# A change to a kernel

A Trainium2 kernel in Tile for eight cores. Each change is traced through the code before it is run; then its result is given, and at the end why.

## The kernel

This version passes the check below.

~~~python
import math
import concourse.bass as bass
from concourse import mybir
from concourse.libnrt import (
    PhysicalAddress,
    get_dma_mask_from_physical,
    logical_to_physical_core_id,
)
BF = mybir.dt.bfloat16
F32 = mybir.dt.float32
ALU = mybir.AluOpType
ACT = mybir.ActivationFunctionType
AX = mybir.AxisListType
ENG = mybir.EngineType
NB = 4
NWARM = 8
C = 128
L = 1024
KC = 8
EPS = 1e-5
def input_shard_spec():
    eight = ("core_a", "core_b", "hbm")
    return {"x": (eight, None, None), "ctx_4096": (eight, None, None)}
def kernel(tc, ins, outs):
    nc = tc.nc
    out = outs[0]
    x_d, y_d = ins["x"], ins["ctx_4096"]
    i0 = lambda n: ins["L0_xattn_" + n]
    i1 = lambda n: ins["L1_xattn_" + n]
    col = lambda ap: ap[:].unsqueeze(1)
    from contextlib import ExitStack
    with ExitStack() as es:
        cst = es.enter_context(tc.tile_pool(name="cst", bufs=1))
        wts = es.enter_context(tc.tile_pool(name="wts", bufs=1))
        big = es.enter_context(tc.tile_pool(name="big", bufs=1))
        wk2 = es.enter_context(tc.tile_pool(name="wk2", bufs=2))
        rcv = es.enter_context(tc.tile_pool(name="rcv", bufs=1))
        drm = es.enter_context(tc.tile_pool(name="drm", bufs=1, space=bass.MemoryType.DRAM))
        psS = es.enter_context(tc.tile_pool(name="psS", bufs=2, space=bass.MemoryType.PSUM))
        psP = es.enter_context(tc.tile_pool(name="psP", bufs=2, space=bass.MemoryType.PSUM))
        psM = es.enter_context(tc.tile_pool(name="psM", bufs=2, space=bass.MemoryType.PSUM))
        kp = lambda ap: ap[:, :].rearrange("(k p) n -> p k n", p=128)
        SC0 = 1.0 / math.sqrt(128.0)
        SC1 = 1.0 / math.sqrt(32.0)
        warm = cst.tile([128, 512], BF, name="warm")
        nc.vector.memset(warm[:], 0.0)
        wrm1 = cst.tile([128, 1], F32, name="wrm1")
        nc.scalar.activation(out=wrm1[:], in_=warm[:, 0:1], func=ACT.Exp)
        idb = cst.tile([128, 128], BF, name="idb")
        nc.gpsimd.memset(idb[:], 0.0)
        nc.gpsimd.affine_select(out=idb[:], in_=idb[:], compare_op=ALU.not_equal, fill=1.0,
                                base=0, pattern=[[-1, 128]], channel_multiplier=1)
        pw = psP.tile([128, 512], F32, name="pw", tag="p")
        for i in range(NWARM):
            nc.tensor.matmul(pw[:], lhsT=warm[:, 0:128], rhs=warm[:], start=True, stop=True)
        y = [big.tile([C, L], BF, name=f"y{b}") for b in range(NB)]
        x = [big.tile([C, L], BF, name=f"x{b}") for b in range(NB)]
        for b in range(NB):
            nc.sync.dma_start(out=y[b][:], in_=y_d[b, :, :])
        w0 = {}
        for n in ("Wk", "Wq", "Wo", "Wv"):
            w0[n] = cst.tile([C, C], BF, name="l0" + n)
            nc.scalar.dma_start(out=w0[n][:], in_=i0(n)[:, :])
        wk = wts.tile([128, KC, 256], BF, name="wk")
        wv = wts.tile([128, KC, 256], BF, name="wv")
        for b in range(NB):
            nc.sync.dma_start(out=x[b][:], in_=x_d[b, :, :])
        nc.sync.dma_start(out=wk[:], in_=kp(i1("Wk")))
        nc.sync.dma_start(out=wv[:], in_=kp(i1("Wv")))
        bk4 = cst.tile([4, C], BF, name="bk4")
        bq36 = cst.tile([36, C], BF, name="bq36")
        vb = cst.tile([C, 1], BF, name="vb")
        vbo = cst.tile([C, 1], BF, name="vbo")
        vgw = cst.tile([C, 1], BF, name="vgw")
        vgb = cst.tile([C, 1], BF, name="vgb")
        gwB = cst.tile([C, C], BF, name="gwB")
        nc.gpsimd.dma_start(out=bk4[:], in_=i0("bk")[:].unsqueeze(0).to_broadcast([4, C]))
        nc.gpsimd.dma_start(out=bq36[32:36, :], in_=i0("bq")[:].unsqueeze(0).to_broadcast([4, C]))
        msk = cst.tile([128, 8, 16], BF, name="msk")
        nc.gpsimd.memset(msk[:], 0.0)
        nc.gpsimd.affine_select(out=msk[:], in_=msk[:], compare_op=ALU.is_ge, fill=-1e30,
                                base=0, pattern=[[-16, 8], [0, 16]], channel_multiplier=1)
        nc.gpsimd.affine_select(out=msk[:], in_=msk[:], compare_op=ALU.is_ge, fill=-1e30,
                                base=15, pattern=[[16, 8], [0, 16]], channel_multiplier=-1)
        akv = cst.tile([128, KC, 32], BF, name="akv")
        aq = cst.tile([128, KC, 32], BF, name="aq")
        ao = cst.tile([128, KC, 32], BF, name="ao")
        bkv = cst.tile([128, 512], BF, name="bkv")
        bq = cst.tile([128, 1024], BF, name="bq")
        bo = cst.tile([128, 1024], BF, name="bo")
        yT = big.tile([128, KC, NB, 132], BF, name="yT")
        xT = big.tile([128, KC, NB, 132], BF, name="xT", tag="xT")
        S36 = cst.tile([128, 64], F32, name="S36")
        l36 = cst.tile([36, 128], F32, name="l36")
        r36 = cst.tile([36, NB, 128], F32, name="r36")
        Lc = cst.tile([1, 36], BF, name="Lc")
        nhalf = cst.tile([128, NB], F32, name="nhalf")
        onesN = cst.tile([128, 128], F32, name="onesN")
        negB = cst.tile([128, 128], BF, name="negB")
        sel = cst.tile([128, 8, 128], BF, name="sel")
        v = big.tile([128, NB, 8, 33], BF, name="v")
        nm = [cst.tile([128, 4, 32], BF, name=f"nm{i}") for i in range(2)]
        nc.vector.memset(yT[:, :, :, 128:129], 1.0)
        nc.vector.memset(bkv[0:32, :], 0.0)
        nc.vector.memset(S36[:], 0.0)
        nc.vector.memset(l36[:], 0.0)
        nc.vector.memset(r36[:], 0.0)
        nc.vector.memset(Lc[:], float(L))
        nc.vector.memset(xT[:, :, :, 128:129], 1.0)
        nc.vector.memset(onesN[:], 1.0 / (C * L))
        nc.vector.memset(negB[:], -1.0)
        nc.vector.memset(nhalf[:], -0.5)
        nc.vector.memset(aq[:], 0.0)
        nc.vector.memset(bq[0:32, :], 0.0)
        nc.vector.memset(ao[:], 0.0)
        nc.vector.memset(bo[0:32, :], 0.0)
        nc.vector.memset(v[:, :, :, 32:33], 1.0)
        for i in range(2):
            nc.vector.memset(nm[i][:], 0.0)
        nc.gpsimd.dma_start(out=akv[:, :, 0:16], in_=kp(i1("Ak")))
        nc.gpsimd.dma_start(out=akv[:, :, 16:32], in_=kp(i1("Av")))
        nc.gpsimd.dma_start(out=bkv[0:16, 0:256], in_=i1("Bk")[:, :])
        nc.gpsimd.dma_start(out=bkv[16:32, 256:512], in_=i1("Bv")[:, :])
        nc.gpsimd.dma_start(out=vb[:], in_=col(i0("bv")))
        nc.gpsimd.dma_start(out=vbo[:], in_=col(i0("bo")))
        nc.gpsimd.dma_start(out=vgw[:], in_=col(i0("gn_w")))
        nc.gpsimd.dma_start(out=vgb[:], in_=col(i0("gn_b")))
        nc.gpsimd.dma_start(out=gwB[:], in_=i0("gn_w")[:].unsqueeze(0).to_broadcast([C, C]))
        nc.gpsimd.dma_start(out=aq[:, :, 0:16], in_=kp(i1("Aq")))
        nc.gpsimd.dma_start(out=bq[0:16, :], in_=i1("Bq")[:, :])
        nc.gpsimd.dma_start(out=ao[:, :, 0:16], in_=kp(i1("Ao")))
        nc.gpsimd.dma_start(out=bo[0:16, :], in_=i1("Bo")[:, :])
        wq = [wts.tile([128, 2, 1024], BF, name=f"wq{h}") for h in range(4)]
        wo = [wts.tile([128, 2, 1024], BF, name=f"wo{h}") for h in range(4)]
        ld = lambda t, n, h: nc.sync.dma_start(
            out=t[h][:], in_=i1(n)[256 * h : 256 * h + 256, :].rearrange("(k p) n -> p k n", p=128))
        for h in range(4):
            ld(wq, "Wq", h)
        wT = cst.tile([128, 3, 128], BF, name="wT")
        wqkf = cst.tile([128, 256], F32, name="wqkf")
        cg = cst.tile([128, NB], F32, name="cg")
        vgw32 = cst.tile([128, 1], F32, name="vgw32")
        vgb32 = cst.tile([128, 1], F32, name="vgb32")
        gbD = cst.tile([128, 128], BF, name="gbD")
        d4 = lambda p0: idb[p0 : p0 + 4, p0 : p0 + 4].unsqueeze(2).to_broadcast([4, 4, 128])
        def l0_weights():
            ptw = psM.tile([128, 3, 128], BF, name="ptw", tag="m")
            for i, n in enumerate(("Wq", "Wk", "Wo")):
                nc.tensor.transpose(ptw[:, i, :], w0[n][:], idb[:])
            nc.scalar.copy(out=wT[:], in_=ptw[:])
            nc.scalar.copy(out=wqkf[:], in_=ptw[:, 0:2, :])
            nc.vector.tensor_tensor(out=r36[0:4, :, :], in0=bk4[:].unsqueeze(1).to_broadcast([4, 4, 128]),
                                    in1=d4(0), op=ALU.mult)
            nc.vector.tensor_copy(out=l36[32:36, :], in_=bq36[32:36, :])
        def flip(src, dst, b):
            pt = psM.tile([128, KC, 128], BF, name="pt", tag="m")
            for k in range(KC):
                nc.tensor.transpose(pt[:, k, :], src[b][:, 128 * k : 128 * k + 128], idb[:])
            nc.vector.tensor_copy(out=dst[:, :, b, 0:128], in_=pt[:])
        def gram(src, pg, b):
            for k in range(KC):
                nc.tensor.matmul(pg[:, b // 2, 132 * (b % 2) : 132 * (b % 2) + 129], lhsT=src[:, k, b, 0:128],
                                 rhs=src[:, k, b, 0:129], start=(k == 0), stop=(k == KC - 1))
        def parts(pg):
            w = pg[:, :, 0:264].rearrange("p i (j n) -> p i j n", n=132)
            return w[:, :, :, 0:128], w[:, :, :, 128:129]
        four = lambda t: t[:].rearrange("p (i j) n -> p i j n", i=2)
        pg = psS.tile([128, 2, 512], F32, name="pg", tag="s")
        for b in range(NB):
            flip(y, yT, b)
            if b == 1:
                l0_weights()
            gram(yT, pg, b)
        pgG, pgS = parts(pg)
        nc.vector.tensor_copy(
            out=S36[:].rearrange("p (r c) -> p r c", c=32)[:, :, 0:4].rearrange("p r (i j) -> p r i j", i=2),
            in_=pgS.squeeze(3).unsqueeze(1).to_broadcast([128, 2, 2, 2]))
        g = cst.tile([128, NB, 128], BF, name="g")
        nc.scalar.copy(out=four(g), in_=pgG)
        pr = psM.tile([128, 256], F32, name="pr", tag="m")
        nc.tensor.matmul(pr[0:36, :], lhsT=S36[:, 0:36], rhs=wqkf[:], start=True, stop=False)
        nc.tensor.matmul(pr[0:36, 128:256], lhsT=Lc[:], rhs=bk4[0:1, :], start=False, stop=True)
        p1 = psM.tile([128, NB, 128], F32, name="p1", tag="m")
        for b in range(NB):
            nc.tensor.matmul(p1[:, b, :], lhsT=g[:, b, :], rhs=wT[:, 1, :], start=True, stop=True)
        nc.vector.scalar_tensor_tensor(out=r36[32:36, :, :], in0=pr[32:36, 128:256].unsqueeze(1).to_broadcast([4, 4, 128]),
                                       scalar=SC0, in1=d4(32), op0=ALU.mult, op1=ALU.mult)
        nc.vector.tensor_scalar(out=l36[0:4, :], in0=pr[0:4, 0:128], scalar1=SC0, scalar2=None, op0=ALU.mult)
        t1 = cst.tile([128, NB, 128], BF, name="t1")
        nc.scalar.mul(out=t1[:], in_=p1[:], mul=SC0)
        pgx = psS.tile([128, 2, 512], F32, name="pgx", tag="s")
        for b in range(NB):
            flip(x, xT, b)
            gram(xT, pgx, b)
        pxG, pxS = parts(pgx)
        gx = cst.tile([128, NB, 128], F32, name="gx")
        nc.scalar.copy(out=four(gx), in_=pxG)
        sx = cst.tile([128, NB], F32, name="sx")
        nc.vector.tensor_copy(out=sx[:].rearrange("p (i j) -> p i j", i=2), in_=pxS.squeeze(3))
        rep = lambda t: t.unsqueeze(1).to_broadcast([128, NB, 128])
        ps = psM.tile([128, NB, 128], F32, name="ps", tag="m")
        nc.tensor.matmul(ps[:], lhsT=idb[:], rhs=rep(msk[:].rearrange("p a b -> p (a b)")), start=True, stop=False)
        nc.tensor.matmul(ps[:], lhsT=l36[:], rhs=r36[:], start=False, stop=False)
        nc.tensor.matmul(ps[:], lhsT=wT[:, 0, :], rhs=t1[:], start=False, stop=True)
        nm0 = cst.tile([128, NB], F32, name="nmx")
        nc.vector.tensor_reduce(out=nm0[:], in_=ps[:], axis=AX.X, op=ALU.max, negate=True)
        a_e = cst.tile([128, NB, 128], F32, name="a_e")
        a_s = cst.tile([128, NB], F32, name="a_s")
        for b in range(NB):
            nc.scalar.activation(out=a_e[:, b, :], in_=ps[:, b, :], func=ACT.Exp, bias=nm0[:, b : b + 1],
                                 accum_out=a_s[:, b : b + 1])
        a_r = cst.tile([128, NB], F32, name="a_r")
        nc.vector.reciprocal(out=a_r[:], in_=a_s[:])
        a_n = cst.tile([128, NB, 128], BF, name="a_n")
        nc.vector.tensor_tensor(out=a_n[:], in0=a_e[:], in1=a_r[:].unsqueeze(2).to_broadcast([128, NB, 128]), op=ALU.mult)
        pb = psM.tile([128, NB, 128], F32, name="pb", tag="m")
        for b in range(NB):
            nc.tensor.matmul(pb[:, b, :], lhsT=a_n[:, b, :], rhs=wT[:, 2, :], start=True, stop=True)
        b1 = cst.tile([128, NB, 128], BF, name="b1")
        nc.scalar.copy(out=b1[:], in_=pb[:])
        pm = psM.tile([128, NB, 128], F32, name="pm", tag="m")
        nc.tensor.matmul(pm[:], lhsT=idb[:], rhs=rep(idb[:]), start=True, stop=False)
        nc.tensor.matmul(pm[:], lhsT=w0["Wv"][:], rhs=b1[:], start=False, stop=True)
        m32 = cst.tile([128, NB, 128], F32, name="m32")
        nc.scalar.copy(out=m32[:], in_=pm[:])
        pcv = psM.tile([128, NB], F32, name="pcv", tag="m")
        for b in range(NB):
            nc.tensor.matmul(pcv[:, b : b + 1], lhsT=b1[:, b, :], rhs=vb[:], start=True, stop=True)
        cv2 = cst.tile([128, NB], F32, name="cv2")
        nc.vector.tensor_tensor(out=cv2[:], in0=pcv[:], in1=vbo[:].to_broadcast([128, NB]), op=ALU.add)
        pu0 = psM.tile([128, NB], F32, name="pu0", tag="m")
        for b in range(NB):
            nc.tensor.matmul(pu0[:, b : b + 1], lhsT=m32[:, b, :], rhs=sx[:, b : b + 1], start=True, stop=True)
        pz = psM.tile([128, NB, 128], F32, name="pz", tag="m")
        for b in range(NB):
            nc.tensor.matmul(pz[:, b, :], lhsT=gx[:, b, :], rhs=m32[:, b, :], start=True, stop=True)
        st = cst.tile([128, 2, NB], F32, name="st")
        sc = cst.tile([128, 2, NB], F32, name="sc")
        wv2 = cst.tile([128, NB], F32, name="wv2")
        zj = cst.tile([128, NB, 128], BF, name="zj")
        nc.vector.tensor_scalar(out=sc[:, 0, :], in0=cv2[:], scalar1=float(L), scalar2=None, op0=ALU.mult)
        nc.vector.tensor_copy(out=st[:, 0, :], in_=pu0[:])
        nc.vector.scalar_tensor_tensor(out=wv2[:], in0=st[:, 0, :], scalar=2.0, in1=sc[:, 0, :], op0=ALU.mult, op1=ALU.add)
        nc.vector.tensor_tensor(out=sc[:, 1, :], in0=wv2[:], in1=cv2[:], op=ALU.mult)
        for b in range(NB):
            nc.vector.scalar_tensor_tensor(out=zj[:, b, :], in0=pz[:, b, :], scalar=1.0, in1=m32[:, b, :],
                                           op0=ALU.mult, op1=ALU.mult, accum_out=st[:, 1, b : b + 1])
        pn = psM.tile([128, 2, NB], F32, name="pn0", tag="m")
        nc.tensor.matmul(pn[:], lhsT=onesN[:], rhs=sc[:], start=True, stop=False)
        nc.tensor.matmul(pn[:], lhsT=onesN[:], rhs=st[:], start=False, stop=True)
        mv = cst.tile([128, 2, NB], F32, name="mv")
        nc.vector.tensor_copy(out=mv[:], in_=pn[:])
        m2 = cst.tile([128, NB], F32, name="m2")
        nc.vector.tensor_tensor(out=m2[:], in0=mv[:, 0, :], in1=mv[:, 0, :], op=ALU.mult)
        ve = cst.tile([128, NB], F32, name="ve")
        nc.vector.scalar_tensor_tensor(out=ve[:], in0=mv[:, 1, :], scalar=EPS, in1=m2[:], op0=ALU.add, op1=ALU.subtract)
        rs = cst.tile([128, NB], F32, name="rs")
        nc.gpsimd.tensor_tensor(out=rs[:], in0=ve[:], in1=nhalf[:], op=ALU.pow)
        mg = cst.tile([128, NB, 128], F32, name="mg")
        nc.vector.tensor_tensor(out=mg[:], in0=m32[:], in1=rep(gwB[:]), op=ALU.mult)
        nc.vector.tensor_copy(out=vgw32[:], in_=vgw[:])
        nc.vector.tensor_copy(out=vgb32[:], in_=vgb[:])
        nc.vector.tensor_tensor(out=cg[:], in0=cv2[:], in1=vgw[:].to_broadcast([128, NB]), op=ALU.mult)
        nc.vector.tensor_scalar(out=gbD[:], in0=idb[:], scalar1=vgb32[:], scalar2=None, op0=ALU.mult)
        tt = cst.tile([128, NB], F32, name="tt")
        nc.vector.scalar_tensor_tensor(out=tt[:], in0=mv[:, 0, :], scalar=vgw32[:], in1=cg[:], op0=ALU.mult, op1=ALU.subtract)
        dr = cst.tile([128, NB], F32, name="dr")
        nc.vector.tensor_tensor(out=dr[:], in0=tt[:], in1=rs[:], op=ALU.mult)
        wp = cst.tile([128, NB, 128], BF, name="wp")
        dg = cst.tile([128, NB, 128], BF, name="dg")
        for b in range(NB):
            if b < 2:
                nc.vector.tensor_scalar(out=wp[:, b, :], in0=mg[:, b, :], scalar1=rs[:, b : b + 1], scalar2=None, op0=ALU.mult)
            else:
                nc.scalar.activation(out=wp[:, b, :], in_=mg[:, b, :], func=ACT.Identity, scale=rs[:, b : b + 1])
            nc.vector.scalar_tensor_tensor(out=dg[:, b, :], in0=idb[:], scalar=dr[:, b : b + 1], in1=gbD[:],
                                           op0=ALU.mult, op1=ALU.subtract)
        gbc = cst.tile([128, NB], F32, name="gbc")
        nc.vector.tensor_tensor(out=gbc[:], in0=vgb32[:].to_broadcast([128, NB]), in1=dr[:], op=ALU.subtract)
        x1T = big.tile([128, KC, NB, 128], BF, name="x1T", tag="xT")
        for b in range(NB):
            for h in range(2):
                po = (psP, psM)[h].tile([128, 4, 128], F32, name=f"po{h}", tag="pm"[h])
                for k in range(4):
                    kk = 4 * h + k
                    nc.tensor.matmul(po[:, k, :], lhsT=x[b][:, 128 * kk : 128 * kk + 128], rhs=wp[:, b, :],
                                     start=(k == 0), stop=False)
                nc.tensor.matmul(po[:], lhsT=negB[:], rhs=rep(dg[:, b, :]), start=False, stop=True)
                (nc.scalar.copy, nc.vector.tensor_copy)[h](out=x1T[:, 4 * h : 4 * h + 4, b, :], in_=po[:])
        for s in range(1, 4):
            nc.vector.tensor_copy(out=bkv[32 * s : 32 * s + 32, :], in_=bkv[0:32, :])
        kTr = big.tile([128, 2, NB * C], BF, name="kTr")
        kT = big.tile([128, 8, NB * C], BF, name="kT")
        kd = drm.tile([128, 2, NB * C], BF, name="kd")
        pu = psP.tile([128, 512], F32, name="pu", tag="p")
        for k in range(KC):
            s = k % 4
            nc.tensor.matmul(pu[32 * s : 32 * s + 32, :], lhsT=akv[:, k, :], rhs=yT[:, k, :, 0:128],
                             start=(k < 4), stop=(k >= 4))
        ukv = cst.tile([128, 512], BF, name="ukv")
        nc.scalar.mul(out=ukv[:], in_=pu[:], mul=2.0)
        for hh in range(2):
            pk = psP.tile([128, 512], F32, name="pk", tag="p")
            for k in range(KC):
                nc.tensor.matmul(pk[:], lhsT=wk[:, k, 128 * hh : 128 * hh + 128], rhs=yT[:, k, :, 0:128],
                                 start=(k == 0), stop=False)
            nc.tensor.matmul(pk[:], lhsT=bkv[:, 128 * hh : 128 * hh + 128], rhs=ukv[:], start=False, stop=True)
            nc.scalar.copy(out=kTr[:, hh, :], in_=pk[:])
            nc.sync.dma_start(out=kd[:, hh, :], in_=kTr[:, hh, :])
            for s in range(4):
                nc.sync.dma_start(out=kT[32 * s : 32 * s + 32, 4 * hh : 4 * hh + 4, :],
                                  in_=kd[:, hh, :].rearrange("(g d) t -> d g t", d=32))
        for h in range(4):
            ld(wo, "Wo", h)
        for b in range(NB):
            pv = psP.tile([128, 512], F32, name="pv", tag="p")
            for k in range(KC):
                nc.tensor.matmul(pv[:, 0:256], lhsT=yT[:, k, b, 0:128], rhs=wv[:, k, :],
                                 start=(k == 0), stop=False)
            nc.tensor.matmul(pv[:, 0:256], lhsT=ukv[:, 128 * b : 128 * b + 128], rhs=bkv[:, 256:512],
                             start=False, stop=True)
            nc.vector.tensor_copy(out=v[:, b, :, 0:32], in_=pv[:, 0:256].rearrange("p (g d) -> p g d", g=8))
        for s in range(4):
            if s:
                nc.gpsimd.tensor_copy(out=bq[32 * s : 32 * s + 32, :], in_=bq[0:32, :])
            nc.gpsimd.tensor_copy(
                out=sel[32 * s : 32 * s + 32, :, :],
                in_=idb[32 * s : 32 * s + 32, 32 * s : 32 * s + 8].unsqueeze(2).to_broadcast([32, 8, 128]),
            )
        for s in range(1, 4):
            nc.gpsimd.tensor_copy(out=bo[32 * s : 32 * s + 32, :], in_=bo[0:32, :])
        qT = [[wk2.tile([128, 4, 2 * C], BF, name=f"qT{hh}") for hh in range(2)] for _ in range(2)]
        def q_proj(pr_):
            xs = lambda k: x1T[:, k, 2 * pr_ : 2 * pr_ + 2, :]
            pu = psP.tile([128, 512], F32, name="puq", tag="p")
            for k in range(KC):
                s = k % 4
                nc.tensor.matmul(pu[32 * s : 32 * s + 32, 0:256], lhsT=aq[:, k, :], rhs=xs(k),
                                 start=(k < 4), stop=(k >= 4))
            uq = wk2.tile([128, 256], BF, name="uq")
            nc.scalar.mul(out=uq[:], in_=pu[:, 0:256], mul=2.0)
            for hh in range(2):
                for j in range(4):
                    ns = slice(128 * (4 * hh + j), 128 * (4 * hh + j) + 128)
                    pq = psP.tile([128, 512], F32, name="pq", tag="p")
                    for k in range(KC):
                        nc.tensor.matmul(pq[:, 0:256], lhsT=wq[k // 2][:, k % 2, ns], rhs=xs(k),
                                         start=(k == 0), stop=False)
                    nc.tensor.matmul(pq[:, 0:256], lhsT=bq[:, ns], rhs=uq[:], start=False, stop=True)
                    nc.scalar.copy(out=qT[pr_][hh][:, j, :], in_=pq[:, 0:256])
        recv = [rcv.tile([128, 7, w], BF, name=f"recv{i}") for i, w in enumerate((1024, 1024, 1024, 512, 512))]
        ob = [big.tile([128, 1024], BF, name=f"ob{b}") for b in range(NB)]
        ctxT = {}
        nmTs, cxs = {}, {}
        def nat(b, hh, half):
            pr_, bo_ = b // 2, 128 * (b % 2)
            ts = slice(128 * b, 128 * b + 128)
            pn = psS.tile([128, 2, 4, 128], F32, name="pn", tag="s")
            for j in range(4):
                for s in range(2):
                    pp = slice(32 * (2 * half + s), 32 * (2 * half + s) + 32)
                    nc.tensor.matmul(pn[:, s, j, :], lhsT=qT[pr_][hh][pp, j, bo_ : bo_ + 128],
                                     rhs=kT[pp, 4 * hh + j, ts], start=True, stop=True)
            nc.vector.tensor_reduce(out=nm[b % 2][:, 2 * half : 2 * half + 2, 4 * hh : 4 * hh + 4], in_=pn[:],
                                    axis=AX.X, op=ALU.max, negate=True)
        def nat_end(b):
            pt = psM.tile([128, 128], BF, name="pnt", tag="m")
            nc.tensor.transpose(pt[:], nm[b % 2][:].rearrange("p a b -> p (a b)"), idb[:])
            nmTs[b] = wk2.tile([128, 128], BF, name="nmT")
            nc.vector.tensor_copy(out=nmTs[b][:], in_=pt[:])
            cxs[b] = wk2.tile([128, 8, 4, 32], BF, name="cx")
        def sct(b, hh, half):
            pr_, bo_ = b // 2, 128 * (b % 2)
            ts = slice(128 * b, 128 * b + 128)
            pst = psS.tile([128, 2, 4, 128], F32, name="pst", tag="s")
            for j in range(4):
                for s in range(2):
                    pp = slice(32 * (2 * half + s), 32 * (2 * half + s) + 32)
                    nc.tensor.matmul(pst[:, s, j, :], lhsT=kT[pp, 4 * hh + j, ts],
                                     rhs=qT[pr_][hh][pp, j, bo_ : bo_ + 128], start=(j == 0), stop=False)
            for j in range(4):
                for s in range(2):
                    pp = slice(32 * (2 * half + s), 32 * (2 * half + s) + 32)
                    nc.tensor.matmul(pst[:, s, j, :], lhsT=sel[pp, 4 * hh + j, :], rhs=nmTs[b][pp, :],
                                     start=False, stop=(j == 3))
            pT = wk2.tile([128, 2, 4, 128], BF, name="pT", bufs=3)
            nc.scalar.activation(out=pT[:], in_=pst[:], func=ACT.Exp, scale=SC1)
            pc = psM.tile([128, 4, 2, 33], F32, name="pc", tag="m")
            for s in range(2):
                for j in range(4):
                    nc.tensor.matmul(pc[:, j, s, :], lhsT=pT[:, s, j, :], rhs=v[:, b, 4 * hh + j, :],
                                     start=True, stop=True)
            rc = wk2.tile([128, 4, 2, 1], F32, name="rc")
            nc.vector.reciprocal(out=rc[:], in_=pc[:, :, :, 32:33])
            nc.vector.tensor_tensor(out=cxs[b][:, 4 * hh : 4 * hh + 4, 2 * half : 2 * half + 2, :],
                                    in0=pc[:, :, :, 0:32],
                                    in1=rc[:].to_broadcast([128, 4, 2, 32]), op=ALU.mult)
        def sct_end(b):
            pt2 = psM.tile([128, KC, 128], BF, name="pt2", tag="m")
            cxf = cxs[b][:].rearrange("p c s d -> p (c s d)")
            for k in range(KC):
                nc.tensor.transpose(pt2[:, k, :], cxf[:, 128 * k : 128 * k + 128], idb[:])
            ctxT[b] = wk2.tile([128, KC, 128], BF, name="ctxT")
            nc.vector.tensor_copy(out=ctxT[b][:], in_=pt2[:])
        TILES = [(hh, half) for hh in range(2) for half in range(2)]
        def attn(b):
            nat_end(b)
            for t in TILES:
                sct(b, *t)
                if b + 1 < NB:
                    nat(b + 1, *t)
            sct_end(b)
        SW = 512
        def o_proj(b, cc):
            ct = ctxT[b]
            pu = psM.tile([128, 128], F32, name="puo", tag="m")
            for k in range(KC):
                s = k % 4
                nc.tensor.matmul(pu[32 * s : 32 * s + 32, :], lhsT=ao[:, k, :], rhs=ct[:, k, :],
                                 start=(k < 4), stop=(k >= 4))
            uo = wk2.tile([128, 128], BF, name="uo")
            nc.scalar.mul(out=uo[:], in_=pu[:], mul=2.0)
            for h in range(2):
                hs = slice(512 * h, 512 * h + 512)
                pf = psP.tile([128, 512], F32, name="pf", tag="p")
                nc.tensor.matmul(pf[:], lhsT=wp[:, b, :], rhs=x[b][:, hs], start=True, stop=False)
                for k in range(KC):
                    nc.tensor.matmul(pf[:], lhsT=ct[:, k, :], rhs=wo[k // 2][:, k % 2, hs], start=False, stop=False)
                nc.tensor.matmul(pf[:], lhsT=uo[:], rhs=bo[:, hs], start=False, stop=True)
                nc.scalar.activation(out=ob[b][:, hs], in_=pf[:], func=ACT.Identity, bias=gbc[:, b : b + 1])
                if b == NB - 1:
                    send(b, hs, 3 + h, cc)
            if b < NB - 1:
                send(b, slice(0, 1024), b, cc)
        def send(b, hs, i, cc):
            nc.scalar.dma_start(out=out[b, :, hs], in_=ob[b][:, hs])
            rv = recv[i]
            for arm in tc.SwitchCoreId([ENG.Pool], n=SW):
                me = arm.logical % 8
                root = logical_to_physical_core_id(arm.logical - me, arm.node_id_4, trn_type="TRN2")
                if me == 0:
                    inc = sum(
                        bin(get_dma_mask_from_physical(
                            logical_to_physical_core_id(arm.logical + r, arm.node_id_4, trn_type="TRN2"), root)).count("1")
                        for r in range(1, 8))
                    if i == 0:
                        cc.wait_entry_barrier(synchronizes=[rv[:]])
                    cc.wait_inc(cc.sems[i], inc, acquire=[rv[:]])
                else:
                    pa = PhysicalAddress.from_phys(root, node_id=arm.node_id_4)
                    cc.remote_dma(rv[:, me - 1, :], ob[b][:, hs], remote_sem=cc.sems[i],
                                  pid=pa.pnc, routing_id=pa.rid,
                                  dma_engine_mask=get_dma_mask_from_physical(arm.pa.phys, root))
            for arm in tc.SwitchCoreId([ENG.SP], n=SW):
                if arm.logical % 8 == 0:
                    nc.sync.dma_start(
                        out=out[:, :, :].rearrange("(r b) p h -> b p r h", b=NB)[b][:, 1:8, hs],
                        in_=rv[:])
        with tc.collective(replica_groups=[list(range(8))], shared_outs=[t[:] for t in recv], sems=len(recv)) as cc:
            q_proj(0)
            for t in TILES:
                nat(0, *t)
            attn(0)
            q_proj(1)
            attn(1)
            o_proj(0, cc)
            attn(2)
            o_proj(1, cc)
            attn(3)
            o_proj(2, cc)
            o_proj(3, cc)
~~~

## The check

Each version is built for the chip and then run in the instruction-level simulator with its race detector on. The run must end, and the outputs must be finite and agree with the reference within bounds. A version can fail by a data race, a semaphore race, a deadlock, NaN or inf, wrong values, a read of memory that it has not written, or a refusal by the build. The simulator fills memory that was never written with NaN and refuses most reads of bytes that still belong to an earlier tile. Tile gives a tile its slot at its first write; tiles of one tag take their slots in the order in which the code first writes them, while other ready work may be reordered; a deadlock over slots is found when the kernel is built. The race detector takes semaphore waits and drains, with what follows from them, as order. Queue order serves between TensorE's matmuls and transposes, except in the row-tile case below; on another engine it does not order a compute instruction's write after an earlier compute instruction's read, whatever the distance. It also counts as data races, when nothing orders them, two engines on one PSUM bank and 32-partition quadrant, reads included; two matmuls from different row tiles of one tiling mode into one bank and quadrant; and two Pool instructions in which different Q7 cores both read or both write the same 16 partitions, the cores being counted from each operand's start partition. A wait on an engine's compute instruction covers its earlier compute instructions. Most reads of SBUF or PSUM bytes last written under another tensor's name are refused, padding included.

## Change 1, to the kernel above

~~~diff
--- before.py
+++ after.py
@@ -61,6 +61,9 @@
         for n in ("Wk", "Wq", "Wo", "Wv"):
             w0[n] = cst.tile([C, C], BF, name="l0" + n)
             nc.scalar.dma_start(out=w0[n][:], in_=i0(n)[:, :])
+        akv = cst.tile([128, KC, 32], BF, name="akv")
+        nc.scalar.dma_start(out=akv[:, :, 0:16], in_=kp(i1("Ak")))
+        nc.scalar.dma_start(out=akv[:, :, 16:32], in_=kp(i1("Av")))
         wk = wts.tile([128, KC, 256], BF, name="wk")
         wv = wts.tile([128, KC, 256], BF, name="wv")
         for b in range(NB):
@@ -71,8 +74,8 @@
         bq36 = cst.tile([36, C], BF, name="bq36")
         vb = cst.tile([C, 1], BF, name="vb")
         vbo = cst.tile([C, 1], BF, name="vbo")
-        vgw = cst.tile([C, 1], BF, name="vgw")
-        vgb = cst.tile([C, 1], BF, name="vgb")
+        vgw32 = cst.tile([C, 1], F32, name="vgw32")
+        vgb32 = cst.tile([C, 1], F32, name="vgb32")
         gwB = cst.tile([C, C], BF, name="gwB")
         nc.gpsimd.dma_start(out=bk4[:], in_=i0("bk")[:].unsqueeze(0).to_broadcast([4, C]))
         nc.gpsimd.dma_start(out=bq36[32:36, :], in_=i0("bq")[:].unsqueeze(0).to_broadcast([4, C]))
@@ -82,7 +85,6 @@
                                 base=0, pattern=[[-16, 8], [0, 16]], channel_multiplier=1)
         nc.gpsimd.affine_select(out=msk[:], in_=msk[:], compare_op=ALU.is_ge, fill=-1e30,
                                 base=15, pattern=[[16, 8], [0, 16]], channel_multiplier=-1)
-        akv = cst.tile([128, KC, 32], BF, name="akv")
         aq = cst.tile([128, KC, 32], BF, name="aq")
         ao = cst.tile([128, KC, 32], BF, name="ao")
         bkv = cst.tile([128, 512], BF, name="bkv")
@@ -117,15 +119,13 @@
         nc.vector.memset(v[:, :, :, 32:33], 1.0)
         for i in range(2):
             nc.vector.memset(nm[i][:], 0.0)
-        nc.gpsimd.dma_start(out=akv[:, :, 0:16], in_=kp(i1("Ak")))
-        nc.gpsimd.dma_start(out=akv[:, :, 16:32], in_=kp(i1("Av")))
+        nc.gpsimd.dma_start(out=vb[:], in_=col(i0("bv")))
+        nc.gpsimd.dma_start(out=vbo[:], in_=col(i0("bo")))
+        nc.gpsimd.dma_start(out=vgw32[:], in_=col(i0("gn_w")))
+        nc.gpsimd.dma_start(out=vgb32[:], in_=col(i0("gn_b")))
+        nc.gpsimd.dma_start(out=gwB[:], in_=i0("gn_w")[:].unsqueeze(0).to_broadcast([C, C]))
         nc.gpsimd.dma_start(out=bkv[0:16, 0:256], in_=i1("Bk")[:, :])
         nc.gpsimd.dma_start(out=bkv[16:32, 256:512], in_=i1("Bv")[:, :])
-        nc.gpsimd.dma_start(out=vb[:], in_=col(i0("bv")))
-        nc.gpsimd.dma_start(out=vbo[:], in_=col(i0("bo")))
-        nc.gpsimd.dma_start(out=vgw[:], in_=col(i0("gn_w")))
-        nc.gpsimd.dma_start(out=vgb[:], in_=col(i0("gn_b")))
-        nc.gpsimd.dma_start(out=gwB[:], in_=i0("gn_w")[:].unsqueeze(0).to_broadcast([C, C]))
         nc.gpsimd.dma_start(out=aq[:, :, 0:16], in_=kp(i1("Aq")))
         nc.gpsimd.dma_start(out=bq[0:16, :], in_=i1("Bq")[:, :])
         nc.gpsimd.dma_start(out=ao[:, :, 0:16], in_=kp(i1("Ao")))
@@ -139,8 +139,6 @@
         wT = cst.tile([128, 3, 128], BF, name="wT")
         wqkf = cst.tile([128, 256], F32, name="wqkf")
         cg = cst.tile([128, NB], F32, name="cg")
-        vgw32 = cst.tile([128, 1], F32, name="vgw32")
-        vgb32 = cst.tile([128, 1], F32, name="vgb32")
         gbD = cst.tile([128, 128], BF, name="gbD")
         d4 = lambda p0: idb[p0 : p0 + 4, p0 : p0 + 4].unsqueeze(2).to_broadcast([4, 4, 128])
         def l0_weights():
@@ -168,7 +166,7 @@
         pg = psS.tile([128, 2, 512], F32, name="pg", tag="s")
         for b in range(NB):
             flip(y, yT, b)
-            if b == 1:
+            if b == 2:
                 l0_weights()
             gram(yT, pg, b)
         pgG, pgS = parts(pg)
@@ -258,10 +256,7 @@
         nc.gpsimd.tensor_tensor(out=rs[:], in0=ve[:], in1=nhalf[:], op=ALU.pow)
         mg = cst.tile([128, NB, 128], F32, name="mg")
         nc.vector.tensor_tensor(out=mg[:], in0=m32[:], in1=rep(gwB[:]), op=ALU.mult)
-        nc.vector.tensor_copy(out=vgw32[:], in_=vgw[:])
-        nc.vector.tensor_copy(out=vgb32[:], in_=vgb[:])
-        nc.vector.tensor_tensor(out=cg[:], in0=cv2[:], in1=vgw[:].to_broadcast([128, NB]), op=ALU.mult)
-        nc.vector.tensor_scalar(out=gbD[:], in0=idb[:], scalar1=vgb32[:], scalar2=None, op0=ALU.mult)
+        nc.vector.tensor_tensor(out=cg[:], in0=cv2[:], in1=vgw32[:].to_broadcast([128, NB]), op=ALU.mult)
         tt = cst.tile([128, NB], F32, name="tt")
         nc.vector.scalar_tensor_tensor(out=tt[:], in0=mv[:, 0, :], scalar=vgw32[:], in1=cg[:], op0=ALU.mult, op1=ALU.subtract)
         dr = cst.tile([128, NB], F32, name="dr")
@@ -277,18 +272,9 @@
                                            op0=ALU.mult, op1=ALU.subtract)
         gbc = cst.tile([128, NB], F32, name="gbc")
         nc.vector.tensor_tensor(out=gbc[:], in0=vgb32[:].to_broadcast([128, NB]), in1=dr[:], op=ALU.subtract)
-        x1T = big.tile([128, KC, NB, 128], BF, name="x1T", tag="xT")
-        for b in range(NB):
-            for h in range(2):
-                po = (psP, psM)[h].tile([128, 4, 128], F32, name=f"po{h}", tag="pm"[h])
-                for k in range(4):
-                    kk = 4 * h + k
-                    nc.tensor.matmul(po[:, k, :], lhsT=x[b][:, 128 * kk : 128 * kk + 128], rhs=wp[:, b, :],
-                                     start=(k == 0), stop=False)
-                nc.tensor.matmul(po[:], lhsT=negB[:], rhs=rep(dg[:, b, :]), start=False, stop=True)
-                (nc.scalar.copy, nc.vector.tensor_copy)[h](out=x1T[:, 4 * h : 4 * h + 4, b, :], in_=po[:])
+        nc.gpsimd.tensor_scalar(out=gbD[:], in0=idb[:], scalar1=vgb32[:], scalar2=None, op0=ALU.mult)
         for s in range(1, 4):
-            nc.vector.tensor_copy(out=bkv[32 * s : 32 * s + 32, :], in_=bkv[0:32, :])
+            nc.gpsimd.tensor_copy(out=bkv[32 * s : 32 * s + 32, :], in_=bkv[0:32, :])
         kTr = big.tile([128, 2, NB * C], BF, name="kTr")
         kT = big.tile([128, 8, NB * C], BF, name="kT")
         kd = drm.tile([128, 2, NB * C], BF, name="kd")
@@ -329,6 +315,16 @@
             )
         for s in range(1, 4):
             nc.gpsimd.tensor_copy(out=bo[32 * s : 32 * s + 32, :], in_=bo[0:32, :])
+        x1T = big.tile([128, KC, NB, 128], BF, name="x1T", tag="xT")
+        for b in range(NB):
+            for h in range(2):
+                po = (psP, psM)[h].tile([128, 4, 128], F32, name=f"po{h}", tag="pm"[h])
+                for k in range(4):
+                    kk = 4 * h + k
+                    nc.tensor.matmul(po[:, k, :], lhsT=x[b][:, 128 * kk : 128 * kk + 128], rhs=wp[:, b, :],
+                                     start=(k == 0), stop=False)
+                nc.tensor.matmul(po[:], lhsT=negB[:], rhs=rep(dg[:, b, :]), start=False, stop=True)
+                (nc.scalar.copy, nc.vector.tensor_copy)[h](out=x1T[:, 4 * h : 4 * h + 4, b, :], in_=po[:])
         qT = [[wk2.tile([128, 4, 2 * C], BF, name=f"qT{hh}") for hh in range(2)] for _ in range(2)]
         def q_proj(pr_):
             xs = lambda k: x1T[:, k, 2 * pr_ : 2 * pr_ + 2, :]
~~~

### Trace

1. The hunks, in the diff's order.
   - `akv` is declared earlier; its two loads move from the Pool queue to the ACT queue, after the four `w0` loads.
   - `vgw` and `vgb` (BF) go; `vgw32` and `vgb32` (F32, `[128, 1]`) are now DMA targets.
   - The old `akv` declaration goes.
   - The Pool loads are reordered: `vb`, `vbo`, `vgw32`, `vgb32`, `gwB`, then `bkv`.
   - The late declarations of `vgw32` and `vgb32` go.
   - `l0_weights()` runs at `b == 2`, not 1 (PSUM tag "m").
   - The two copies into `vgw32`/`vgb32` go, `cg` reads `vgw32`, and the VectorE write of `gbD` goes from this place.
   - The x1T block goes from after `gbc`; a Pool write of `gbD` and Pool copies of `bkv` stand there.
   - The x1T block (tags "xT", "p", "m") reappears after the `bo` copies.

2. `akv` on the ACT queue. Does the load cast there? `w0` and `Wk` already go by `nc.scalar` and `nc.sync` into BF tiles, and the Trainium skill's page on DMA says a casting DMA needs the GpSimd queue, so those weights are BF in DRAM. The dtype of `Ak` is not printed, but it belongs to the same input set. Ranges 0:16 and 16:32 cover all 32 columns, and the first read is the `pu` matmul much later, under the name `akv`. Closed on the printed lines.

3. `vgw32` and `vgb32` as F32 targets. If the source is BF this DMA casts; it is issued by `nc.gpsimd`, which the rule in step 2 allows. `col` gives `[128, 1]` on both sides. Every partition is written before `cg`, `tt` and `gbc` read them. A search for `vgw[` and `vgb[` in the changed code finds no remaining read: the copies are removed and `cg` names `vgw32`. `cg` takes F32 `cv2` with an F32 broadcast, both starting at partition 0. Closed.

4. `l0_weights` at `b == 2`. Order of first writes on tag "m": pt0, pt1, pt2, ptw, pt3, then pr, p1. Before it was pt0, pt1, ptw, pt2, pt3. With two slots, ptw waits for the release of pt1, whose only reader is the `yT` copy, and pt3 waits for pt2's copy. No copy needs a later tile. `wT`, `wqkf`, `r36[0:4]` and `l36[32:36]` are still written before `pr`, `p1` and `ps`, since the loop ends at `b == 3`. No cycle.

5. `gbD`. The remaining lines in program order are:
   `nc.vector.scalar_tensor_tensor(out=dg[:, b, :], in0=idb[:], scalar=dr[:, b : b + 1], in1=gbD[:], ...)` inside `for b in range(NB)`,
   then `gbc = ...` and its subtract,
   then `nc.gpsimd.tensor_scalar(out=gbD[:], in0=idb[:], scalar1=vgb32[:], ...)`.
   Does any earlier line write `gbD`? Its declaration, `gbD = cst.tile([128, 128], BF, name="gbD")`, writes nothing. There is no memset of it, and no DMA has it as target. The hunk at `cg` deletes the VectorE write that stood above the loop.
   Trip b = 0 reads 128 x 128 BF elements, 256 bytes per partition, with no producer. Trips 1, 2 and 3 read the same. The one write comes after all four reads.

6. Can the scheduler put the write first? Dependencies follow the order in which accesses are traced: four reads, then a write, which makes the write a write-after-read that waits for the reads. Nothing makes the reads wait for the Pool instruction. Reordering of ready work therefore cannot repair the data: the tile is read with no prior write. Its slot is also only given at its first write, so at the read no written bytes exist under the name `gbD`. The failure is a read of unwritten memory, on every schedule. If it were let through, NaN fill would reach `dg`, then `po` through `negB`, then `x1T`; that comes later than the read itself.

7. The Pool copies of `bkv`. For s = 1, 2, 3 they read 0:32 and write 32:64, 64:96, 96:128. Every instruction reads partitions 0–31 with cores counted from the operand's start, so the same cores read them each time. The destination ranges are disjoint. The source rows come from the memset and the two Pool DMAs, with semaphores supplied by Tile. The `pk` and `pv` matmuls read `bkv` later. Closed.
   The Pool `tensor_scalar` itself has SBUF operands only, starting at partition 0; GpSimd is barred from PSUM. As an operand form it is legal, so its fault is its place.

8. The moved x1T block. Tag "xT" has one slot. `xT` is last read by `gram(xT, pgx, 3)`, far before x1T's first write, so the move only delays that. Tag "p" now runs pu, pk, pk, pv x 4, then po0 x 4, then puq; each is read out by a copy that needs nothing later. Tag "m" gets po1 after `pn0`. `x`, `wp`, `dg` and `negB` are persistent tiles of their own. The first reader of x1T, `q_proj(0)`, still comes after. No cycle and no stale name.

9. Weighing. The early loads, the F32 vectors, the later `l0_weights`, the Pool `bkv` copies and the moved x1T block hold by their quoted lines. The `dg` loop's read of `gbD` ahead of its only write does not hold, and it is certain on every schedule. The expected first failure is a read of memory never written. A refusal while tracing the slotless tile, or NaN reported further on, are less likely forms of the same fault.

Verdict before the run: it reads memory that it has not written, or goes out of bounds (chance of passing: 3 in 100).

### Result

The version read memory that it had not written, or went out of bounds.

~~~text
concourse.bass_interp.WorkerFailure: Worker process crashed during simulation: 1 (exit code 1), 2 (exit code 1), 3 (exit code 1), 4 (exit code 1), 5 (exit code 1), 6 (exit code 1), 7 (exit code 1), 8 (exit code 1)
Worker 1 raised RuntimeError: Attempt to read data for sbuf tensor gbD_247 (id: 61) accessed memory that's uninitialized
(The other workers' errors are in this exception's `raised`, and on stderr.)
~~~

## Trying a fix

Steps 5 and 6 of the trace already found this fault. The `gbD_247` of the message is the tile `gbD`, read as `in1=gbD[:]` in the `dg` loop ahead of its only write. A repair must trace that write before the loop; beside `cg` it stays on Pool and `vgb32` is already loaded.

~~~diff
--- before.py
+++ after.py
@@ -258,4 +258,5 @@
         nc.vector.tensor_tensor(out=mg[:], in0=m32[:], in1=rep(gwB[:]), op=ALU.mult)
         nc.vector.tensor_tensor(out=cg[:], in0=cv2[:], in1=vgw32[:].to_broadcast([128, NB]), op=ALU.mult)
+        nc.gpsimd.tensor_scalar(out=gbD[:], in0=idb[:], scalar1=vgb32[:], scalar2=None, op0=ALU.mult)
         tt = cst.tile([128, NB], F32, name="tt")
         nc.vector.scalar_tensor_tensor(out=tt[:], in0=mv[:, 0, :], scalar=vgw32[:], in1=cg[:], op0=ALU.mult, op1=ALU.subtract)
@@ -273,5 +274,4 @@
         gbc = cst.tile([128, NB], F32, name="gbc")
         nc.vector.tensor_tensor(out=gbc[:], in0=vgb32[:].to_broadcast([128, NB]), in1=dr[:], op=ALU.subtract)
-        nc.gpsimd.tensor_scalar(out=gbD[:], in0=idb[:], scalar1=vgb32[:], scalar2=None, op0=ALU.mult)
         for s in range(1, 4):
             nc.gpsimd.tensor_copy(out=bkv[32 * s : 32 * s + 32, :], in_=bkv[0:32, :])
~~~

All 128 x 128 elements of `gbD` get a producer before the four reads, so each read waits for Pool. No tile or byte is added. The main risk is one the first fault hid: this Pool instruction reads `idb` from partition 0, while the `sel` copies read it from 32, 64 and 96, so different Q7 cores read the same partitions. Unless waits order them, the detector may report that. A pass is still the likelier outcome. Chance of passing: 73 in 100.

The patched version passed the check.

The pass confirms that `gbD` now has its producer before the `dg` loop and that the detector reports nothing on the Pool reads of `idb`; it was not run on a chip, and it does not show what orders those reads against the `sel` copies. The patch cures the fault. It gives up only the late place behind `gbc`. The former VectorE line at the same spot would also serve, but takes back the move to Pool.

## Why change 1 failed

The rule comes from the stated check: a version fails by a read of memory that it has not written. Before the change the VectorE write of `gbD` stood below the `cg` line and above the `dg` loop, so Tile traced it first and made the reads wait for it.

The results on a chip could be wrong too (not run). The code makes `dg` depend on `gbD`, so leftover SBUF bytes would pass through `negB` and `dg` into `x1T` and the queries.

The trace in hindsight. The forecast before the run was right. Step 5 decided it by listing the lines that touch `gbD`, and step 6 showed that scheduling cannot repair the order; both hold. Step 2 rested on inputs whose dtype is not printed; since the kernel was built and simulated, the ACT-queue loads of `akv` were accepted. The patched version keeps the moved x1T block, the Pool copies of `bkv` and `l0_weights` at b = 2, which settles steps 4, 7 and 8 for the simulator only.

To carry over. When a change moves a tile's only write to another engine or another place, find the tile's first read in program order and check that the write still stands above it; Tile builds its dependencies from that order.
